# A change to a kernel

A Trainium2 kernel in Tile for eight cores. Each change is traced through the code before it is run; then its result is given, and at the end why.

## The inputs

From the reference program:

~~~python
kernel_name = 'mk_metaformer_d1_conv_nchw768_r4_2f63f2'
_drawn_inputs = setup_float32
def setup_float32(seed: int=0):
    np.random.seed(seed)
    _w = jnp.asarray
    def _rec_inputs():
        import jax
        import jax.numpy as jnp
        _gk = jax.random.key(0)
        x = -0.0002221 + 1 * jax.random.normal(jax.random.fold_in(_gk, 1), (8, 192, 16, 16), jnp.float32)
        return x
    x = _rec_inputs()
    def _L0_conv_setup():
        import jax, jax.numpy as jnp
        import numpy as np
        K = 7
        PAD = K // 2
        EPS = 1e-12
        def _offsets():
            offs = []
            offs += [(i, i) for i in range(K)]
            offs += [(i, K // 2) for i in range(K)]
            offs += [(i, K - 1 - i) for i in range(K)]
            offs += [(K // 2, i) for i in range(K)]
            return offs
        key = jax.random.key(0)
        k1, k2, k3 = jax.random.split(key, 3)
        B, C, H, W = (8, 192, 16, 16)
        OUT_C = 192
        feature = jax.random.normal(k1, (B, C, H, W), dtype=jnp.float32)
        conv_w = jax.random.normal(k2, (OUT_C, C + 4 * K), dtype=jnp.float32) * 0.02
        conv_b = jax.random.normal(k3, (OUT_C,), dtype=jnp.float32) * 0.02
        return {'feature': feature, 'conv_w': conv_w, 'conv_b': conv_b}
    _L0_conv_all = _L0_conv_setup()
    _L0_conv_in = {k: v for k, v in _L0_conv_all.items() if k in ('conv_w', 'conv_b')}
    del _L0_conv_all
    def _L0_ffn_setup():
        import jax, jax.numpy as jnp
        import numpy as np
        E = 8
        TOP_K = 2
        CAP_RATIO = 1.2
        key = jax.random.key(0)
        k1, k2, k3, k4 = jax.random.split(key, 4)
        B, L, D, H = (2, 512, 192, 512)
        x = jax.random.normal(k1, (B, L, D), dtype=jnp.float32)
        Wg = jax.random.normal(k2, (D, E), dtype=jnp.float32) * 0.02
        W1 = jax.random.normal(k3, (E, D, 2 * H), dtype=jnp.float32) * 0.02
        W2 = jax.random.normal(k4, (E, H, D), dtype=jnp.float32) * 0.02
        return {'x': x, 'Wg': Wg, 'W1': W1, 'W2': W2}
    _L0_ffn_all = _L0_ffn_setup()
    _L0_ffn_in = {k: v for k, v in _L0_ffn_all.items() if k in ('Wg', 'W1', 'W2')}
    del _L0_ffn_all
    return {'x': x, 'L0_conv_conv_w': _L0_conv_in['conv_w'], 'L0_conv_conv_b': _L0_conv_in['conv_b'], 'L0_ffn_Wg': _L0_ffn_in['Wg'], 'L0_ffn_W1': _L0_ffn_in['W1'], 'L0_ffn_W2': _L0_ffn_in['W2']}
def setup_float32(seed=0):
    import zlib
    import numpy as np
    out = dict(_drawn_inputs(seed))
    spreads = {}
    factors = {'L0_conv_conv_b': 2.894, 'L0_ffn_Wg': 5.361, 'L0_ffn_W1': 4.639, 'L0_ffn_W2': 4.642}
    for name, (base, spread) in spreads.items():
        noise = np.random.default_rng([zlib.crc32(name.encode()), seed]).standard_normal(out[name].shape)
        drawn = base * np.exp(spread * noise) if base else spread * noise
        out[name] = jnp.asarray(drawn.astype(out[name].dtype))
    for name, factor in factors.items():
        out[name] = (out[name] * factor).astype(out[name].dtype)
    return out
def setup_inputs():
    return {k: jnp.asarray(v).astype(jnp.bfloat16) for k, v in setup_float32(0).items()}
~~~

## The kernel

This version passes the check below.

~~~python
import ml_dtypes
import numpy as np
import concourse.bass as bass
from concourse import mybir
from concourse.libnrt import PhysicalAddress, get_dma_mask_from_physical, logical_to_physical_core_id
F32 = mybir.dt.float32
BF16 = mybir.dt.bfloat16
U32 = mybir.dt.uint32
ALU = mybir.AluOpType
ACTF = mybir.ActivationFunctionType
POOL = mybir.EngineType.Pool
SP = mybir.EngineType.SP
ORDERED = {SP, mybir.EngineType.PE, mybir.EngineType.DVE, mybir.EngineType.Activation, POOL}
B, C, HW = 8, 192, 256
E, H = 8, 512
CAP = 307
PAD = 52
S = 96
GROUPS = [list(range(8))]
def input_shard_spec():
    return {"x": (("core_a", "core_b", "hbm"), None, None, None)}
def offsets():
    K = 7
    o = [(i, i) for i in range(K)] + [(i, 3) for i in range(K)]
    o += [(i, K - 1 - i) for i in range(K)] + [(3, i) for i in range(K)]
    return [(r - 3, c - 3) for r, c in o]
def valid_table():
    t = np.zeros((128, 2, 28), np.float32)
    for blk in range(2):
        for p in range(128):
            h, w = divmod(blk * 128 + p, 16)
            for k, (dr, dc) in enumerate(offsets()):
                t[p, blk, k] = 0 <= h + dr < 16 and 0 <= w + dc < 16
    return t.reshape(128, 56)
def kernel(tc, ins, outs):
    nc = tc.nc
    x, out = ins["x"], outs[0]
    cw_d, cb_d = ins["L0_conv_conv_w"], ins["L0_conv_conv_b"]
    wg_d, w1_d, w2_d = ins["L0_ffn_Wg"], ins["L0_ffn_W1"], ins["L0_ffn_W2"]
    rank_d = nc.dram_tensor("rank_d", [E, 256], BF16)
    wt_d = nc.dram_tensor("wt_d", [256, E], BF16)
    vt_d = nc.inline_tensor(valid_table(), name="valid_tab")
    before = 2.0 * (np.arange(8)[:, None] < np.arange(8)[None, :])
    low_d = nc.inline_tensor(np.repeat(before[:, :, None], 128, 2).astype(ml_dtypes.bfloat16), name="low_tab")
    with (
        tc.sbuf_pool(name="c", bufs=1) as cp,
        tc.sbuf_pool(name="wk", bufs=3) as wk,
        tc.psum_pool(name="ps", bufs=1) as ps,
        tc.manual_schedule(engines=ORDERED),
    ):
        def bank(i, shape, dtype, name):
            return ps.tile(shape, dtype, name=name, tag=f"b{i}")
        xc = cp.tile([96, 2, 256], BF16, name="xc")
        nc.sync.dma_start(xc[:], x[0].rearrange("(j p) h w -> p j (h w)", p=96))
        cw = cp.tile([96, 2, 221], BF16, name="cw")
        nc.scalar.dma_start(cw[:, :, 0:220], cw_d.rearrange("(j p) c -> p j c", p=96))
        wg = cp.tile([96, 2, 8], BF16, name="wg")
        nc.sync.dma_start(wg[:], wg_d.rearrange("(j p) e -> p j e", p=96))
        nc.sync.dma_start(cw[:, :, 220:221], cb_d.rearrange("(j p o) -> p j o", p=96, o=1))
        vt = cp.tile([128, 2, 28], F32, name="vt")
        nc.sync.dma_start(vt[:], vt_d[:, :].rearrange("p (b k) -> p b k", b=2))
        wA = cp.tile([128, E, 1024], BF16, name="wA")
        wB = cp.tile([128, E, 512], BF16, name="wB")
        w2 = cp.tile([128, E, 4, 192], BF16, name="w2")
        def load_1(e):
            ee = slice(e, e + 2)
            nc.sync.dma_start(wA[:, ee], w1_d[ee, 0:128, :].rearrange("e p f -> p e f"))
        def load_2(e):
            ee = slice(e, e + 2)
            for hlf in range(2):
                nc.sync.dma_start(wB[64 * hlf:64 * hlf + 64, ee],
                                  w1_d[ee, 128:192, 512 * hlf:512 * hlf + 512].rearrange("e p f -> p e f"))
        def load_3(e):
            ee = slice(e, e + 2)
            nc.sync.dma_start(w2[:, ee], w2_d[ee].rearrange("e (p b) d -> p e b d", b=4))
        for e in range(0, E - 2, 2):
            load_1(e)
            load_2(e)
            load_3(e)
        pid = nc.sync.partition_id()
        lower = cp.tile([128, 1, 128], BF16, name="lower")
        every = cp.tile([128, 16], BF16, name="every")
        spin = cp.tile([128, 3], F32, name="spin")
        nc.vector.memset(spin[:, 1:2], 1e-6)
        eps6 = spin[:, 1:2]
        nc.vector.memset(spin[0:1, 2:3], 1.0)
        nc.scalar.activation(spin[0:1, 2:3], spin[0:1, 2:3], ACTF.Abs_reciprocal_sqrt)
        shift = cp.tile([128, 128], BF16, name="shift")
        nc.vector.memset(shift[:], 1.0)
        nc.gpsimd.affine_select(shift[:], shift[:], [[-1, 128]], ALU.is_equal, 0.0, base=0, channel_multiplier=1)
        ident = shift[:]
        prods = cp.tile([96, 12, 2, PAD + 256], BF16, name="prods")
        nc.vector.memset(prods[:, :, :, 0:PAD], 0.0)
        neg1 = cp.tile([96, 96], BF16, name="neg1")
        nc.vector.memset(neg1[:], -1.0)
        cen = cp.tile([96, 96], BF16, name="cen")
        nc.vector.tensor_scalar(cen[:], ident[:96, :96], 192.0, -1.0, op0=ALU.mult, op1=ALU.add)
        ones = cp.tile([128, 256], BF16, name="ones")
        nc.vector.memset(ones[:], 1.0)
        mh = cp.tile([128, 2], F32, name="mh")
        nc.vector.memset(mh[:], -0.5)
        eps5 = cp.tile([128, 1], F32, name="eps5")
        nc.vector.memset(eps5[:], 1e-5)
        corrT = [cp.tile([29, 128], BF16, name=f"corrT{b}") for b in range(2)]
        for b in range(2):
            nc.vector.memset(corrT[b][:], 1.0)
        nc.gpsimd.memset(prods[:, :, :, PAD + 204:PAD + 256], 0.0)
        iota8 = cp.tile([128, 8], F32, name="iota8")
        nc.gpsimd.iota(iota8[:], [[1, 8]], base=0, channel_multiplier=0, allow_small_or_imprecise_dtypes=True)
        tri = cp.tile([128, 128], BF16, name="tri")
        nc.gpsimd.memset(tri[:], 2.0)
        nc.gpsimd.affine_select(tri[:], tri[:], [[1, 128]], ALU.is_ge, 0.0, base=0, channel_multiplier=-1)
        nc.gpsimd.affine_select(tri[:], tri[:], [[1, 128]], ALU.not_equal, 1.0, base=0, channel_multiplier=-1)
        twos = cp.tile([128, 128], BF16, name="twos")
        nc.gpsimd.memset(twos[:], 2.0)
        slots = cp.tile([128, S], BF16, name="slots")
        nc.gpsimd.iota(slots[:], [[2, S]], base=1, channel_multiplier=0, allow_small_or_imprecise_dtypes=True)
        slot_no = cp.tile([S, 1], F32, name="slot_no")
        nc.gpsimd.iota(slot_no[:], [[1, 1]], base=1, channel_multiplier=2, allow_small_or_imprecise_dtypes=True)
        ohs = cp.tile([128, 2, 128], BF16, name="ohs")
        for t in (lower, every, ohs):
            nc.gpsimd.memset(t[:], 0.0)
        nc.sync.dma_start(lower[0:8], low_d[:, bass.ds(pid, 1), :])
        mine = cp.tile([1, 16], BF16, name="mine")
        exchange = tc.collective(replica_groups=GROUPS, shared_outs=[every[0:8]], sems=1, stream="cnt")
        cc = exchange.__enter__()
        def spin_pe(n, i):
            idle = bank(i, [128, 256], F32, "idle")
            while n > 0:
                nc.tensor.matmul(idle[:, 0:min(n, 256)], ones[:, 0:128], ones[:, 0:min(n, 256)], start=True, stop=True)
                n -= 256
        cps = [bank(i, [96, 256], F32, f"cps{i}") for i in range(2)]
        for j in range(2):
            for i in range(2):
                nc.tensor.matmul(cps[j][:], (cen if i == j else neg1)[:], xc[:, i, :], start=(i == 0), stop=(i == 1))
        sq = cp.tile([96, 2, 256], BF16, name="sq")
        cc_ = cp.tile([96, 2, 256], BF16, name="cc_")
        for j in range(2):
            nc.scalar.activation(sq[:, j, :], cps[j][:], ACTF.Square, scale=1.0 / 192)
            nc.vector.tensor_scalar(cc_[:, j, :], cps[j][:], 1.0 / 192, None, op0=ALU.mult)
        ssq = bank(2, [96, 256], F32, "ssq")
        wps = bank(3, [96, 2, 192], BF16, "wps")
        def turn_w(oj):
            for j in range(2):
                nc.tensor.transpose(wps[:, j, 96 * oj:96 * oj + 96], cw[:, oj, 96 * j:96 * j + 96], ident[:96, :96])
        csp = bank(5, [96, 8], F32, "csp")
        wgc = cp.tile([96, 2, 9], F32, name="wgc")
        G = cp.tile([96, 2, 2, 18], BF16, name="G")
        nc.vector.memset(wgc[:, :, 8:9], -1.0 / 192)
        for j in range(2):
            nc.tensor.matmul(ssq[:], ones[:96, 0:96], sq[:, j, :], start=(j == 0), stop=(j == 1))
            turn_w(j)
            if j == 0:
                for i in range(2):
                    nc.tensor.matmul(csp[:], ones[:96, 0:96], wg[:, i, :], start=(i == 0), stop=(i == 1))
        nc.vector.scalar_tensor_tensor(wgc[:, :, 0:8], csp[:].unsqueeze(1).to_broadcast([96, 2, 8]), -1.0 / 192, wg[:],
                                       ALU.mult, ALU.add)
        qrow = cp.tile([96, 256], BF16, name="qrow")
        rrow = cp.tile([96, 256], BF16, name="rrow")
        nc.scalar.activation(qrow[:], ssq[:], ACTF.Abs_reciprocal_sqrt, scale=2.0 ** 60)
        nc.scalar.copy(G[:, 0, :, 0:9], wgc[:])
        nc.scalar.activation(rrow[:], ssq[:], ACTF.Abs_reciprocal_sqrt, bias=eps6[:96], scale=1.0 / 192)
        chat = cp.tile([96, 2, 256], BF16, name="chat")
        cr = cp.tile([96, 2, 256], BF16, name="cr")
        nc.vector.tensor_scalar(qrow[:], qrow[:], 1e15 / 2 ** 30, 2.0 ** 30, op0=ALU.min, op1=ALU.mult)
        nc.vector.tensor_tensor(G[:, 1, :, 0:9], wgc[:], G[:, 0, :, 0:9], ALU.subtract)
        nc.vector.tensor_tensor(chat[:], cc_[:], qrow[:].unsqueeze(1).to_broadcast([96, 2, 256]), ALU.mult)
        wcps = bank(4, [29, 192], BF16, "wcps")
        for oj in range(2):
            nc.tensor.transpose(wcps[:, 96 * oj:96 * oj + 96], cw[:, oj, 192:221], ident[:96, :96])
        X = [bank(i, [128, 192], F32, f"X{i}")[:] for i in (6, 7)]
        for blk in range(2):
            for j in range(2):
                nc.tensor.matmul(X[blk][:, 96 * j:96 * j + 96], xc[:, j, 128 * blk:128 * blk + 128], ident[:96, :96],
                                 start=(j == 0), stop=False, skip_group_check=True)
        R0 = bank(5, [128, 4], F32, "R0")
        for col, src in ((0, sq), (2, xc)):
            for blk in range(2):
                for j in range(2):
                    nc.tensor.matmul(R0[:, col + blk:col + blk + 1], src[:, j, 128 * blk:128 * blk + 128], ones[:96, 0:1],
                                     start=(j == 0), stop=(j == 1))
        def window(k, n0, j):
            return prods[:, k, j, PAD + n0:PAD + n0 + 128]
        offs = offsets()
        flat = [dr * 16 + dc for dr, dc in offs]
        half = [(o, s) for o, s in enumerate(flat) if s > 0]
        index = {dd: o for o, dd in enumerate(offs)}
        pooled = [2, 5, 8]
        order = [k for k in range(12) if k not in pooled]
        def product(k):
            o, s = half[k]
            eng = nc.gpsimd if k in pooled else nc.vector
            eng.tensor_tensor(prods[:, k, :, PAD:PAD + 256 - s], chat[:, :, 0:256 - s], chat[:, :, s:256], ALU.mult)
        corr = bank(1, [128, 2, 28], F32, "corr")
        def product_sums(k):
            o, s = half[k]
            neg = index[(-offs[o][0], -offs[o][1])]
            for blk in range(2):
                for col, n0 in ((o, 128 * blk), (neg, 128 * blk - s)):
                    for j in range(2):
                        nc.tensor.matmul(corr[:, blk, col:col + 1], window(k, n0, j), ones[:96, 0:1],
                                         start=(j == 0), stop=(j == 1))
        cenb = cp.tile([128, 2], BF16, name="cenb")
        def centre_sums():
            nc.tensor.matmul(corr[:, :, 3:28:7], ident, cenb[:].unsqueeze(2).to_broadcast([128, 2, 4]), start=True,
                             stop=True)
        nm = cp.tile([128, 2], F32, name="nm")
        rt = cp.tile([128, 2], F32, name="rt")
        nrm = cp.tile([128, 2], F32, name="nrm")
        for k in pooled:
            product(k)
        nc.scalar.activation(rt[:], R0[:, 0:2], ACTF.Abs_reciprocal_sqrt, bias=eps6, scale=1.0 / 192)
        Mp = bank(2, [96, 3, 9], F32, "Mp")
        for i, (c0, n) in enumerate(((0, 96), (96, 96), (192, 29))):
            for oj in range(2):
                for part in range(2):
                    nc.tensor.matmul(Mp[0:n, i, :], cw[:, oj, c0:c0 + n], G[:, part, oj, 0:9],
                                     start=(oj + part == 0), stop=(oj + part == 2))
        wcT = cp.tile([29, 192], BF16, name="wcT")
        wcg = cp.tile([29, 2, 9], BF16, name="wcg")
        nc.scalar.copy(wcT[:], wcps[:])
        nc.scalar.copy(G[:, 0, :, 9:18], Mp[:, 0:2, :])
        nc.scalar.copy(wcg[:, 0, :], Mp[0:29, 2, :])
        WT = cp.tile([96, 2, 192], BF16, name="WT")
        nc.scalar.copy(WT[:], wps[:])
        for k in order[:3]:
            product(k)
        nc.scalar.mul(nm[:], R0[:, 2:4], -1.0 / 192)
        for blk in range(2):
            nc.scalar.mul(nrm[:, blk:blk + 1], nm[:, blk:blk + 1], rt[:, blk:blk + 1])
        nc.vector.tensor_tensor(G[:, 1, :, 9:18], Mp[:, 0:2, :], G[:, 0, :, 9:18], ALU.subtract)
        nc.vector.tensor_tensor(wcg[:, 1, :], Mp[0:29, 2, :], wcg[:, 0, :], ALU.subtract)
        for k in order[3:]:
            product(k)
        nc.vector.tensor_scalar(cenb[:], R0[:, 0:2], 1e30, 1.0, op0=ALU.mult, op1=ALU.min)
        product_sums(order[0])
        product_sums(order[1])
        product_sums(pooled[0])
        product_sums(order[2])
        PQ = bank(4, [128, 2, 18], F32, "PQ")
        for blk in range(2):
            for part in range(2):
                for j in range(2):
                    nc.tensor.matmul(PQ[:, blk, :], xc[:, j, 128 * blk:128 * blk + 128], G[:, part, j, :],
                                     start=(blk + part + j == 0), stop=False, skip_group_check=True)
        wsp = bank(3, [128, 9], F32, "wsp")
        for part in range(2):
            for j in range(2):
                nc.tensor.matmul(wsp[:], ones[:96, 0:128], G[:, part, j, 9:18], start=(part + j == 0),
                                 stop=(part + j == 2))
        wsg = cp.tile([128, 9], F32, name="wsg")
        nc.scalar.copy(wsg[:], wsp[:])
        product_sums(order[3])
        product_sums(pooled[1])
        for k in order[4:7]:
            product_sums(k)
        product_sums(pooled[2])
        for k in order[7:]:
            product_sums(k)
        centre_sums()
        nc.vector.tensor_tensor(cr[:], cc_[:], rrow[:].unsqueeze(1).to_broadcast([96, 2, 256]), ALU.mult)
        rw = cp.tile([128, 2, 9], F32, name="rw")
        zr = cp.tile([128, 2, 9], F32, name="zr")
        for blk in range(2):
            nc.scalar.mul(rw[:, blk, :], wsg[:], nrm[:, blk:blk + 1])
        def conv_x_logits():
            for blk in range(2):
                nc.vector.scalar_tensor_tensor(zr[:, blk, :], PQ[:, blk, 9:18], rt[:, blk:blk + 1], rw[:, blk, :],
                                               ALU.mult, ALU.add)
        def conv_x(blk):
            for j in range(2):
                nc.tensor.matmul(X[blk], cr[:, j, 128 * blk:128 * blk + 128], WT[:, j, :], start=False, stop=False,
                                 skip_group_check=True)
        corrm = cp.tile([128, 2, 28], BF16, name="corrm")
        lgs = cp.tile([128, 2, 9], F32, name="lgs")
        mx = cp.tile([128, 2, 8], F32, name="mx")
        mi = cp.tile([128, 2, 8], U32, name="mi")
        oh = cp.tile([128, 4, 8], BF16, name="oh")
        ohv = oh[:].rearrange("p (b k) e -> p b (k e)", b=2)
        r2 = cp.tile([128, 2], F32, name="r2")
        nm2 = lgs[:, :, 8]
        dev = cp.tile([128, 2, 192], BF16, name="dev")
        ssd = cp.tile([128, 2], F32, name="ssd")
        hh = [cp.tile([128, 256], BF16, name=f"hh{b}") for b in range(2)]
        accb = cp.tile([128, 2, 192], BF16, name="accb")
        ohw = cp.tile([128, 4, 8], F32, name="ohw")
        wt = cp.tile([128, 2, 8], BF16, name="wt")
        ranks = cp.tile([128, 2, 8], F32, name="ranks")
        flag = cp.tile([1, 1], U32, name="flag")
        parts = ((0, 104), (104, 192))
        oT = [cp.tile([b - a, 256], BF16, name=f"oT{a}") for a, b in parts]
        land = [cp.tile([b - a, 8, 256], BF16, name=f"land{a}") for a, b in parts]
        pick = [cp.tile([128, 2, S], BF16, name=f"pick{e}") for e in range(E)]
        nc.vector.tensor_tensor(corrm[:], corr[:], vt[:], ALU.mult)
        cT = [bank(b, [28, 128], BF16, "cT") for b in (3, 5)]
        conv_x(0)
        for blk in range(2):
            nc.tensor.transpose(cT[blk][:], corrm[:, blk, :], ident)
        conv_x_logits()
        nc.scalar.copy(corrT[0][0:28, :], cT[0][:])
        nc.vector.tensor_copy(corrT[1][0:28, :], cT[1][:])
        conv_x(1)
        for blk in range(2):
            for part in range(2):
                nc.tensor.matmul(PQ[:, blk, 0:9], corrT[blk][:], wcg[:, part, :], start=False,
                                 stop=(blk + part == 2), skip_group_check=True)
        for blk in (1, 0):
            nc.tensor.matmul(X[blk], corrT[blk][:], wcT[:], start=False, stop=True, skip_group_check=True)
        nc.vector.tensor_tensor(lgs[:], PQ[:, :, 0:9], zr[:], ALU.add)
        nc.vector.max(mx[:, 0, :], lgs[:, 0, 0:8])
        nc.vector.max(mx[:, 1, :], lgs[:, 1, 0:8])
        for blk in (1, 0):
            nc.scalar.activation(dev[:, blk, :], X[blk], ACTF.Square, bias=nm2[:, blk:blk + 1],
                                 accum_out=ssd[:, blk:blk + 1])
        nc.scalar.activation(r2[:], ssd[:], ACTF.Abs_reciprocal_sqrt, bias=eps5[:], scale=1.0 / 192)
        for blk in range(2):
            nc.vector.max_index(mi[:, blk, :], mx[:, blk, :], lgs[:, blk, 0:8])
        nc.vector.tensor_tensor(oh[:], iota8[:].unsqueeze(1).to_broadcast([128, 4, 8]),
                                mi[:, :, 0:2].rearrange("p b (k o) -> p b k o", o=1).to_broadcast([128, 2, 2, 8]),
                                ALU.is_equal)
        nc.vector.tensor_scalar(hh[1][:, 0:192], X[1], nm2[:, 1:2], None, op0=ALU.add)
        nc.gpsimd.tensor_tensor(ohs[:, :, 0:8], oh[:, 0::2, :], oh[:, 1::2, :], ALU.add)
        spin_pe(700, 0)
        rks = bank(1, [128, 2, 8], F32, "rks")
        first = True
        for blk in range(2):
            for kk in range(2):
                for mat, src in ((tri, blk),) + (((twos, 0),) if blk else ()):
                    nc.tensor.matmul(rks[:, blk, :], mat[:], ohv[:, src, 8 * kk:8 * kk + 8], start=first, stop=True,
                                     skip_group_check=True)
                    first = False
        rkt = bank(3, [128, 272], F32, "rkt")
        cntp = rkt[0:1, 256:272]
        rkT = cp.tile([E, 256], BF16, name="rkT")
        rb = cp.tile([S, E, 256], BF16, name="rb")
        for b in range(2):
            nc.tensor.matmul(rkt[:, 256:272], ones[:, 0:128], ohv[:, b, :], start=(b == 0), stop=(b == 1), skip_group_check=True)
        spin_pe(100, 0)
        for blk in range(2):
            for mat, src in ((tri, blk),) + (((twos, 0),) if blk else ()):
                nc.tensor.matmul(rkt[:, 128 * blk:128 * blk + 128], ohs[:, src, :], mat[:], start=False, stop=True,
                                 skip_group_check=True)
        def pick_slots(e, eng, rr=ranks):
            for blk in (1, 0):
                eng.tensor_scalar(pick[e][:, blk, :], slots[:], rr[:, blk, e:e + 1], r2[:, blk:blk + 1],
                                  op0=ALU.is_equal, op1=ALU.mult)
        nc.gpsimd.tensor_copy(hh[1][:, 192:256], hh[1][:, 128:192])
        pick_slots(0, nc.vector, rks)
        nc.vector.tensor_copy(ranks[:], rks[:])
        pick_slots(1, nc.vector, rks)
        pick_slots(2, nc.vector, rks)
        nc.scalar.activation(hh[0][:, 0:192], X[0], ACTF.Identity, bias=nm2[:, 0:1])
        nc.scalar.copy(hh[0][:, 192:256], hh[0][:, 128:192])
        nc.scalar.copy(mine[:], cntp)
        nc.scalar.copy(rkT[:], rkt[0:E, 0:256])
        (recv,) = cc.sems
        inc = cc.remote_dma_broadcast_einops(every[0:8], mine[:], remote_sem=recv, repeat="R p f -> S (R p) f")
        cc.wait_inc(recv, inc, acquire=[every[0:8]])
        exchange.__exit__(None, None, None)
        nc.sync.dma_start(rank_d[:, :], rkT[:])
        load_1(E - 2)
        nc.sync.dma_start(rb[:], rank_d[:, :].unsqueeze(0).to_broadcast([S, E, 256]))
        n8 = cp.tile([1, 8], F32, name="n8")
        nc.vector.tensor_tensor(n8[:], mine[:, 0:8], mine[:, 8:16], ALU.add)
        pick_slots(4, nc.gpsimd)
        def route_weights():
            dd = cp.tile([128, 2], F32, name="dd")
            nc.gpsimd.tensor_tensor(dd[:], mx[:, :, 0], mx[:, :, 1], ALU.subtract)
            nc.gpsimd.tensor_tensor(dd[:], dd[:], r2[:], ALU.mult)
            th = cp.tile([128, 2, 1], F32, name="th")
            nc.scalar.activation(th[:, :, 0], dd[:], ACTF.Tanh, scale=0.5)
            w12 = cp.tile([128, 2, 2, 1], F32, name="w12")
            nc.gpsimd.tensor_scalar(w12[:, :, 0, :], th[:], 0.5, 0.5, op0=ALU.mult, op1=ALU.add)
            nc.gpsimd.tensor_scalar(w12[:, :, 1, :], th[:], -0.5, 0.5, op0=ALU.mult, op1=ALU.add)
            nc.gpsimd.tensor_tensor(ohw[:], oh[:], w12[:].rearrange("p b k o -> p (b k) o").to_broadcast([128, 4, 8]),
                                    ALU.mult)
        wtb = cp.tile([S, 256, E], BF16, name="wtb")
        def count():
            pos = bank(7, [128, 2, 16], F32, "pos")
            for blk in range(2):
                for mat, src in ((tri, blk),) + (((twos, 0),) if blk else ()):
                    nc.tensor.matmul(pos[:, blk, :], mat[:], ohv[:, src, :], start=(blk == src == 0), stop=False,
                                     skip_group_check=True)
            for blk in range(2):
                nc.tensor.matmul(pos[:, blk, :], lower[:, 0, :], every[:], start=False, stop=True,
                                 skip_group_check=True)
            return pos
        def capacity(pos):
            kw = cp.tile([128, 2, 16], F32, name="kw")
            nc.vector.scalar_tensor_tensor(kw[:], pos[:], float(2 * CAP - 1),
                                           ohw[:].rearrange("p (b k) e -> p b (k e)", b=2), ALU.is_le, ALU.mult)
            nc.vector.tensor_tensor(wt[:], kw[:, :, 0:8], kw[:, :, 8:16], ALU.add)
            nc.sync.dma_start(wt_d[:, :].rearrange("(b p) e -> p b e", p=128), wt[:])
            load_2(E - 2)
            nc.sync.dma_start(wtb[:], wt_d[:, :].unsqueeze(0).to_broadcast([S, 256, E]))
            load_3(E - 2)
        acts, ups, sgs, xg, yss = {}, {}, {}, {}, {}
        outp = {}
        def gather(*ee, i=2, copy=nc.vector.tensor_copy, xp=None, then=lambda: None):
            if xp is None:
                xp = bank(i, [128, len(ee), 2, S], F32, "xp")[:]
            for k, e in enumerate(ee):
                for j in range(2):
                    for blk in (1, 0):
                        nc.tensor.matmul(xp[:, k, j, :], hh[blk][:, 128 * j:128 * j + 128], pick[e][:, blk, :],
                                         start=(blk == 1), stop=(blk == 0))
            then()
            t = wk.tile([128, len(ee), 2, S], BF16, name="xg", tag=f"xg{len(ee)}", bufs=4 if len(ee) == 1 else 2)
            copy(t[:], xp)
            for k, e in enumerate(ee):
                xg[e] = t[:, k]
        def up_a(g, u, a, x, h0=0, h1=4):
            for hb in range(h0, h1):
                for o, dst in ((0, g), (512, u)):
                    nc.tensor.matmul(dst[:, hb - h0, :], a[:, o + hb:o + 512:4], x[:, 0, :], start=(hb == h0), stop=False,
                                     skip_group_check=True)
        def up_b(g, u, b, x, h0=0, h1=4):
            for hb in range(h0, h1):
                for hlf, dst in ((1, u), (0, g)):
                    pp = slice(64 * hlf, 64 * hlf + 64)
                    nc.tensor.matmul(dst[:, hb - h0, :], b[pp, hb:512:4], x[pp, 1, :], start=False, stop=(hb == h1 - 1),
                                     tile_position=(64 * hlf, 0), skip_group_check=True)
        def A(e):
            i = e % 3
            ups[e] = bank(i, [128, 4, S], F32, "g"), bank(3 + i, [128, 4, S], F32, "u")
            up_a(*ups[e], wA[:, e], xg[e])
        def Bs(e):
            up_b(*ups[e], wB[:, e], xg[e])
            sgs[e] = wk.tile([128, 4, S], BF16, name="sg", tag="sg", bufs=4)
            nc.scalar.activation(sgs[e][:], ups[e][1][:], ACTF.Silu)
        def mult(e):
            acts[e] = wk.tile([128, 4, S], BF16, name="act", tag="act", bufs=5)
            nc.vector.tensor_tensor(acts[e][:], ups[e][0][:], sgs[e][:], ALU.mult)
        def down(e, i, c0=0, c1=192, copy=nc.scalar.copy):
            cols = slice(c0, c1)
            y = bank(i, [S, c1 - c0], F32, "y")
            for hb in range(4):
                nc.tensor.matmul(y[:], acts[e][:, hb, :], w2[:, e, hb, cols], start=(hb == 0), stop=(hb == 3))
            if c0 == 0:
                yss[e] = wk.tile([S, 192], BF16, name="ys", tag="ys", bufs=8)
            copy(yss[e][:, cols], y[:])
        put = cp.tile([S, E, 256], BF16, name="put")
        def weights(e0, e1):
            return wtb[:, :, e0:e1].rearrange("s n e -> s e n")
        here = cp.tile([S, E, 256], BF16, name="here")
        def find_tokens(e0, e1):
            nc.vector.tensor_scalar(here[:, e0:e1, :], rb[:, e0:e1, :], slot_no[:], None, op0=ALU.is_equal)
        def slots_to_tokens(eng, e0, e1):
            eng.tensor_tensor(put[:, e0:e1, :], here[:, e0:e1, :], weights(e0, e1), ALU.mult)
        xT = [cp.tile([b - a, 256], BF16, name=f"xT{a}") for a, b in parts]
        def turn_x(tp):
            for j, (a, b) in enumerate(parts):
                for blk in range(2):
                    nc.tensor.transpose(tp[0:b - a, 256 * j + 128 * blk:256 * j + 128 * blk + 128], accb[:, blk, a:b],
                                        ident)
        def copy_x(tp):
            for j, (a, b) in enumerate(parts):
                nc.vector.tensor_copy(xT[j][:], tp[0:b - a, 256 * j:256 * j + 256])
        def scatter(j, *ee):
            if j not in outp:
                a, b = parts[j]
                outp[j] = bank((2, 5)[j], [b - a, 256], F32, f"outp{j}")
            for e in ee:
                nc.tensor.matmul(outp[j][:], yss[e][:, slice(*parts[j])], put[:, e, :],
                                 start=(e == 0), stop=(e == E - 1), skip_group_check=True)
        def overflow():
            wo = cp.tile([128, 2, 8], F32, name="wo")
            nc.vector.scalar_tensor_tensor(wo[:], ranks[:], float(2 * S), wt[:], ALU.is_gt, ALU.mult)
            xT = cp.tile([128, 2, 256], BF16, name="xT")
            for blk in range(2):
                hs = wk.tile([128, 256], BF16, name="hs", tag="hs", bufs=1)
                nc.vector.tensor_scalar(hs[:], hh[blk][:], r2[:, blk:blk + 1], None, op0=ALU.mult)
                xTp = bank(6, [128, 2, 128], BF16, "xTp")
                for j in range(2):
                    nc.tensor.transpose(xTp[:, j, :], hs[:, 128 * j:128 * j + 128], ident)
                nc.vector.tensor_copy(xT[:, :, 128 * blk:128 * blk + 128], xTp[:])
            with tc.For_i(0, E, 1) as ev:
                wAx = wk.tile([128, 1024], BF16, name="wAx", tag="wAx", bufs=1)
                nc.vector.tensor_copy(wAx[:], wA[:, bass.ds(ev, 1)].rearrange("p o f -> p (o f)"))
                wBx = wk.tile([128, 512], BF16, name="wBx", tag="wBx", bufs=1)
                nc.vector.tensor_copy(wBx[:], wB[:, bass.ds(ev, 1)].rearrange("p o f -> p (o f)"))
                w2x = wk.tile([128, 4, 192], BF16, name="w2x", tag="w2x", bufs=1)
                nc.vector.tensor_copy(w2x[:], w2[:, bass.ds(ev, 1)].rearrange("p o b d -> p (o b) d"))
                wx = wk.tile([128, 2], F32, name="wx", tag="wx", bufs=1)
                nc.vector.tensor_copy(wx[:], wo[:, :, bass.ds(ev, 1)].rearrange("p b o -> p (b o)"))
                for blk in range(2):
                    cols = slice(128 * blk, 128 * blk + 128)
                    act = wk.tile([128, 4, 128], BF16, name="actx", tag="actx", bufs=1)
                    for h in (0, 2):
                        g = bank(6, [128, 2, 128], F32, "gx")
                        u = bank(7, [128, 2, 128], F32, "ux")
                        up_a(g, u, wAx, xT[:, :, cols], h, h + 2)
                        up_b(g, u, wBx, xT[:, :, cols], h, h + 2)
                        sg = wk.tile([128, 2, 128], BF16, name="sgx", tag="sgx", bufs=1)
                        nc.scalar.activation(sg[:], u[:], ACTF.Silu)
                        nc.vector.tensor_tensor(act[:, h:h + 2, :], g[:], sg[:], ALU.mult)
                    y = bank(6, [128, 192], F32, "yx")
                    for hb in range(4):
                        nc.tensor.matmul(y[:], act[:, hb, :], w2x[:, hb, :], start=(hb == 0), stop=(hb == 3))
                    nc.vector.scalar_tensor_tensor(accb[:, blk, :], y[:], wx[:, blk:blk + 1], accb[:, blk, :], ALU.mult,
                                                   ALU.add)
            tpx = bank(7, [128, 512], BF16, "tpx")
            turn_x(tpx)
            copy_x(tpx)
        ov = [out[:, a:b].rearrange("b c h w -> c b (h w)") for a, b in parts]
        def give():
            with tc.collective(replica_groups=GROUPS, shared_outs=[t[:] for t in land], sems=2, stream="out") as cc:
                for arm in tc.SwitchCoreId([POOL, SP], n=128):
                    rank_ = arm.logical % 8
                    root = logical_to_physical_core_id(arm.logical - rank_, arm.node_id_4)
                    pa = PhysicalAddress.from_phys(root, node_id=arm.node_id_4)
                    mask = get_dma_mask_from_physical(arm.pa.phys, root)
                    if rank_:
                        for j in range(2):
                            cc.remote_dma(land[j][:, rank_, :], oT[j][:], remote_sem=cc.sems[j], pid=pa.pnc,
                                          routing_id=pa.rid, dma_engine_mask=mask)
                    else:
                        cc.wait_entry_barrier(synchronizes=[t[:] for t in land])
                        n = sum(get_dma_mask_from_physical(
                            logical_to_physical_core_id(arm.logical + k, arm.node_id_4), root).bit_count()
                            for k in range(1, 8))
                        for j in range(2):
                            nc.sync.dma_start(ov[j][:, 0, :], oT[j][:])
                        for j in range(2):
                            cc.wait_inc(cc.sems[j], n, acquire=[land[j][:]])
                            nc.sync.dma_start(ov[j][:, 1:8, :], land[j][:, 1:8, :])
        spin_pe(300, 0)
        nc.scalar.copy(accb[:, 0, :], X[0])
        gather(0, copy=nc.scalar.copy)
        nc.scalar.activation(spin[0:1, 2:3], spin[0:1, 2:3], ACTF.Silu)
        route_weights()
        gather(1, i=4)
        nc.vector.tensor_copy(accb[:, 1, :], X[1])
        top = cp.tile([1, 8], F32, name="top")
        nc.vector.max(top[:], n8[:])
        nc.vector.tensor_copy(flag[:], top[:, 0:1])
        pick_slots(3, nc.vector)
        pick_slots(5, nc.vector)
        pick_slots(6, nc.gpsimd)
        pick_slots(7, nc.gpsimd)
        A(0)
        gather(2)
        A(1)
        pos = count()
        Bs(0)
        Bs(1)
        capacity(pos)
        both = bank(6, [128, 2 * S + 256], F32, "both")
        tp = both[:, 2 * S:].bitcast(BF16)
        gather(3, xp=both[:, 0:2 * S].rearrange("p (k j s) -> p k j s", k=1, j=2), copy=nc.scalar.copy, then=lambda: turn_x(tp))
        mult(0)
        more = nc.values_load(flag[0:1, 0:1], min_val=0, max_val=256)
        mult(1)
        copy_x(tp)
        A(2)
        gather(4, 5, i=7, copy=nc.scalar.copy)
        A(3)
        Bs(2)
        Bs(3)
        down(0, 6)
        down(1, 7)
        mult(2)
        A(4)
        gather(6, 7, i=6, copy=nc.scalar.copy)
        mult(3)
        find_tokens(4, 8)
        find_tokens(0, 4)
        A(5)
        Bs(4)
        Bs(5)
        mult(4)
        down(2, 7)
        mult(5)
        A(6)
        for e in range(4, 8):
            slots_to_tokens(nc.gpsimd, e, e + 1)
        slots_to_tokens(nc.vector, 0, 2)
        slots_to_tokens(nc.vector, 2, 4)
        down(3, 6)
        A(7)
        Bs(6)
        Bs(7)
        c = parts[0][1]
        vcopy = nc.vector.tensor_copy
        mult(6)
        mult(7)
        down(4, 7)
        scatter(0, 0, 1)
        down(5, 6)
        scatter(0, 2, 3)
        down(6, 0, 0, c)
        down(7, 1, 0, c)
        scatter(0, 4, 5)
        scatter(1, 0)
        scatter(0, 6, 7)
        down(6, 3, c, 192)
        down(7, 4, c, 192)
        scatter(1, 1, 2, 3, 4, 5, 6, 7)
        with tc.If(more > S):
            overflow()
        for j in range(2):
            nc.vector.tensor_tensor(oT[j][:], outp[j][:], xT[j][:], ALU.add)
        give()
~~~

## The check

Each version is built for the chip and then run in the instruction-level simulator with its race detector on. The run must end, and the outputs must be finite and agree with the reference within bounds. A version can fail by a data race, a semaphore race, a deadlock, NaN or inf, wrong values, a read of memory that it has not written, or a refusal by the build. The simulator fills memory that was never written with NaN and refuses most reads of bytes that still belong to an earlier tile. Tile gives a tile its slot at its first write; tiles of one tag take their slots in the order in which the code first writes them, while other ready work may be reordered; a deadlock over slots is found when the kernel is built.

## Change 1, to the kernel above

~~~diff
--- before.py
+++ after.py
@@ -400,10 +400,10 @@
             if xp is None:
                 xp = bank(i, [128, len(ee), 2, S], F32, "xp")[:]
             for k, e in enumerate(ee):
-                for j in range(2):
-                    for blk in (1, 0):
+                for blk in (1, 0):
+                    for j in range(2):
                         nc.tensor.matmul(xp[:, k, j, :], hh[blk][:, 128 * j:128 * j + 128], pick[e][:, blk, :],
-                                         start=(blk == 1), stop=(blk == 0))
+                                         start=(k == j == 0 and blk == 1), stop=(blk == 0), skip_group_check=True)
             then()
             t = wk.tile([128, len(ee), 2, S], BF16, name="xg", tag=f"xg{len(ee)}", bufs=4 if len(ee) == 1 else 2)
             copy(t[:], xp)
@@ -456,12 +456,12 @@
         def copy_x(tp):
             for j, (a, b) in enumerate(parts):
                 nc.vector.tensor_copy(xT[j][:], tp[0:b - a, 256 * j:256 * j + 256])
-        def scatter(j, *ee):
-            if j not in outp:
-                a, b = parts[j]
-                outp[j] = bank((2, 5)[j], [b - a, 256], F32, f"outp{j}")
+        def scatter(j, h, *ee):
+            a, b = parts[j]
+            if (j, h) not in outp:
+                outp[j, h] = bank((2, 5, 6, 7)[2 * j + h], [b - a, 128], F32, "outp")
             for e in ee:
-                nc.tensor.matmul(outp[j][:], yss[e][:, slice(*parts[j])], put[:, e, :],
+                nc.tensor.matmul(outp[j, h][:], yss[e][:, a:b], put[:, e, 128 * h:128 * h + 128],
                                  start=(e == 0), stop=(e == E - 1), skip_group_check=True)
         def overflow():
             wo = cp.tile([128, 2, 8], F32, name="wo")
@@ -470,7 +470,7 @@
             for blk in range(2):
                 hs = wk.tile([128, 256], BF16, name="hs", tag="hs", bufs=1)
                 nc.vector.tensor_scalar(hs[:], hh[blk][:], r2[:, blk:blk + 1], None, op0=ALU.mult)
-                xTp = bank(6, [128, 2, 128], BF16, "xTp")
+                xTp = bank(0, [128, 2, 128], BF16, "xTp")
                 for j in range(2):
                     nc.tensor.transpose(xTp[:, j, :], hs[:, 128 * j:128 * j + 128], ident)
                 nc.vector.tensor_copy(xT[:, :, 128 * blk:128 * blk + 128], xTp[:])
@@ -487,19 +487,19 @@
                     cols = slice(128 * blk, 128 * blk + 128)
                     act = wk.tile([128, 4, 128], BF16, name="actx", tag="actx", bufs=1)
                     for h in (0, 2):
-                        g = bank(6, [128, 2, 128], F32, "gx")
-                        u = bank(7, [128, 2, 128], F32, "ux")
+                        g = bank(0, [128, 2, 128], F32, "gx")
+                        u = bank(1, [128, 2, 128], F32, "ux")
                         up_a(g, u, wAx, xT[:, :, cols], h, h + 2)
                         up_b(g, u, wBx, xT[:, :, cols], h, h + 2)
                         sg = wk.tile([128, 2, 128], BF16, name="sgx", tag="sgx", bufs=1)
                         nc.scalar.activation(sg[:], u[:], ACTF.Silu)
                         nc.vector.tensor_tensor(act[:, h:h + 2, :], g[:], sg[:], ALU.mult)
-                    y = bank(6, [128, 192], F32, "yx")
+                    y = bank(0, [128, 192], F32, "yx")
                     for hb in range(4):
                         nc.tensor.matmul(y[:], act[:, hb, :], w2x[:, hb, :], start=(hb == 0), stop=(hb == 3))
                     nc.vector.scalar_tensor_tensor(accb[:, blk, :], y[:], wx[:, blk:blk + 1], accb[:, blk, :], ALU.mult,
                                                    ALU.add)
-            tpx = bank(7, [128, 512], BF16, "tpx")
+            tpx = bank(1, [128, 512], BF16, "tpx")
             turn_x(tpx)
             copy_x(tpx)
         ov = [out[:, a:b].rearrange("b c h w -> c b (h w)") for a, b in parts]
@@ -585,19 +585,27 @@
         mult(6)
         mult(7)
         down(4, 7)
-        scatter(0, 0, 1)
+        for h in range(2):
+            scatter(0, h, 0, 1)
         down(5, 6)
-        scatter(0, 2, 3)
+        for h in range(2):
+            scatter(0, h, 2, 3)
         down(6, 0, 0, c)
         down(7, 1, 0, c)
-        scatter(0, 4, 5)
-        scatter(1, 0)
-        scatter(0, 6, 7)
+        for h in range(2):
+            scatter(0, h, 4, 5)
+        for h in range(2):
+            scatter(1, h, 0)
+        for h in range(2):
+            scatter(0, h, 6, 7)
         down(6, 3, c, 192)
         down(7, 4, c, 192)
-        scatter(1, 1, 2, 3, 4, 5, 6, 7)
+        for h in range(2):
+            scatter(1, h, 1, 2, 3, 4, 5, 6, 7)
         with tc.If(more > S):
             overflow()
         for j in range(2):
-            nc.vector.tensor_tensor(oT[j][:], outp[j][:], xT[j][:], ALU.add)
+            for h in range(2):
+                cols = slice(128 * h, 128 * h + 128)
+                nc.vector.tensor_tensor(oT[j][:, cols], outp[j, h][:], xT[j][:, cols], ALU.add)
         give()
~~~

### Trace

1. The diff, hunk by hunk.
   - `gather`: `blk` becomes the outer loop and `j` the inner. `start` is true only at `k == j == 0 and blk == 1`, and `skip_group_check=True` is added. It touches the xp banks 2, 4, 6 and 7.
   - `scatter`: gains `h`. `outp` is keyed `(j, h)`, shape `[b - a, 128]`, in banks 2, 5, 6, 7. The moving operand is `put[:, e, 128 * h:128 * h + 128]`.
   - `overflow`: xTp, gx and yx go from bank 6 to 0; ux and tpx go from bank 7 to 1.
   - Call sites: each `scatter` runs for h = 0 and 1.
   - Final add: four adds of 128 columns into `oT[j][:, cols]`.

2. `gather(0)`, one expert: xp is [128, 1, 2, 96] F32, 768 bytes, in bank 2. The issue order is now (blk1, j0, start), (blk1, j1), (blk0, j0, stop), (blk0, j1, stop). Does (blk1, j1), without start, add to stale data? The Trainium skill's PSUM page says that a starting matmul clears the written-bits of the whole 2 KiB bank on the quadrants it writes. M is 128, so all four quadrants are cleared. Columns 96 to 191 have clear bits, so (blk1, j1) overwrites them and sets the bits. The blk 0 matmuls then find set bits in both halves and add. Each half gets blk1 plus blk0, the same two terms as before.

3. Would a start still be needed per j with the new order? A second start at (blk1, j1) would clear the bits of the j0 half while its sum was open, and (blk0, j0) would then overwrite. The new condition issues no second start, so that loss does not arise.

4. `gather(4, 5, i=7)`: 2 × 192 × 4 = 1536 bytes, one bank. For k = 0 the four matmuls run as above. For k = 1, (blk1, j0) has start False; columns 192 to 287 have been untouched since the clear, so their bits are clear and they are overwritten. Columns 288 to 383 follow likewise, then blk 0 adds. `gather(6, 7, i=6)` is the same in bank 6. The stop flags fall mid-bank, which the skill says has no observable effect, and the group check is skipped.

5. `gather(3, xp=both[...])`: xp is columns 0 to 191 of a 448-column F32 tile, 1792 bytes in bank 6. `then()` runs `turn_x(tp)` after every gather matmul. Those bf16 transposes clear the bits of the bank, but no gather sum is open by then, and only bits change, not data. The transposes fill F32 columns 192 to 447, outside xp. No sum is harmed.

6. Do the reordered reads come before their writers? The operands are the same `hh[blk]` and `pick[e]` tiles; blk 1 still leads, and `hh[0]` and every pick are written earlier in the text. Tile tracks each access, so this closes on those dependencies.

7. `scatter` shapes: `yss[e][:, a:b]` is [96, 104] or [96, 88]; `put[:, e, 0:128]` or `[:, e, 128:256]` is [96, 128]. The output [104, 128] or [88, 128] F32 is 512 bytes per partition, inside one bank. Contraction is 96 on both operands and both start at partition 0.

8. Accumulation per key. Key (0, h) receives e = 0, 1, then 2, 3, then 4, 5, then 6, 7; key (1, h) receives 0, then 1 to 7. Start is at e = 0 only, and each key owns a bank, so could h = 1's start clear h = 0's bits? Banks 2 and 5 differ, as do 6 and 7. Eight terms each, none twice.

9. Bank 2 and bank 5 handover. The first write is `scatter(0, h, 0, 1)`, after `down(4, 7)`. Bank 5 is now taken earlier than before. Its last tile is the u of `A(5)`, since 5 % 3 = 2 gives banks 2 and 5. That u is read by Silu in `Bs(5)` and g by `mult(5)`, both well above. No later text uses bank 2 or 5: `A(6)` has 0 and 3, `A(7)` has 1 and 4, and the split downs use 0, 1, 3 and 4.

10. Bank 6 and bank 7 handover. Their first outp write is `scatter(1, h, 0)`. The last earlier tiles are y of `down(5, 6)` and y of `down(4, 7)`, each copied by ScalarE before that text. Does any tile of tag b6 or b7 get written after outp while outp still waits for the final add? `down(6, 3, c, 192)` and `down(7, 4, c, 192)` use 3 and 4. Inside `overflow`, every old 6 and 7 must have moved: xTp, gx, ux, yx and tpx are all changed to 0 or 1. None remains, so no slot cycle forms.

11. Bank 0 and bank 1 in `overflow`. Before it, they hold y of `down(6, 0, 0, c)` and `down(7, 1, 0, c)`, each copied out by ScalarE before the `tc.If`. Within the loop, g in 0 and u in 1 are read by Silu and the multiply, then y takes 0 after the last g; tpx takes 1 after the last u. Row tiles in `up_b` still send half 1 to u and half 0 to g, in different banks.

12. Readiness of the scatter operands: `scatter(0, h, 6, 7)` reads columns 0 to 103 of ys 6 and 7, written by `down(6, 0, 0, c)` and `down(7, 1, 0, c)` above it. `scatter(1, h, 1..7)` reads columns 104 to 191, written by the two downs just above. Experts 0 to 5 have all 192 columns. All of `put` is written before the first scatter.

13. Final add: `outp[j, h][:]` is [104 or 88, 128]; `xT[j][:, cols]` and `oT[j][:, cols]` match. One PSUM input, one SBUF input, bf16 SBUF output: legal for VectorE. The two halves cover 0 to 255, and `give` reads `oT[j][:]` after both. The name `xT` is the outer list, as overflow's own xT is local. Likewise `h` and `cols` in nested functions are their own locals.

14. Weighing: no fault was followed to a failure. The riskiest new access is (blk1, j1), without start, onto columns last used by another tile; it closes on the whole-bank clear by `start=(k == j == 0 and blk == 1)`. Next is the early hold of banks 6 and 7, closed by overflow's move to 0 and 1. A pass is forecast.

Verdict before the run: it passes the check (chance of passing: 95 in 100).

### Result

The version passed the check.

## Why change 1 passed

A near version deadlocked:

~~~text
concourse.bass_interp.DeadlockException: Deadlock detected!
Tile xTp_905 (needed by I-899, BassTileConditionalBlock from kernel.py::605) is waiting for a slot of tag 'b6' of pool 'ps' (bufs=1); all of that tag's slots are held by outp_865.
If the tiles on a line above must be live at the same time, raise bufs= for their tag or give some of them another tag.
Core 0, ins I-1008, InstTensorTensor from kernel.py::610 deadlocked waiting for instruction I-1006, InstTensorCopy from kernel.py::458 to complete in instruction I-1008
[cut]
~~~

From that version to this one:

~~~diff
--- before.py
+++ after.py
@@ -471,5 +471,5 @@
                 hs = wk.tile([128, 256], BF16, name="hs", tag="hs", bufs=1)
                 nc.vector.tensor_scalar(hs[:], hh[blk][:], r2[:, blk:blk + 1], None, op0=ALU.mult)
-                xTp = bank(6, [128, 2, 128], BF16, "xTp")
+                xTp = bank(0, [128, 2, 128], BF16, "xTp")
                 for j in range(2):
                     nc.tensor.transpose(xTp[:, j, :], hs[:, 128 * j:128 * j + 128], ident)
@@ -488,6 +488,6 @@
                     act = wk.tile([128, 4, 128], BF16, name="actx", tag="actx", bufs=1)
                     for h in (0, 2):
-                        g = bank(6, [128, 2, 128], F32, "gx")
-                        u = bank(7, [128, 2, 128], F32, "ux")
+                        g = bank(0, [128, 2, 128], F32, "gx")
+                        u = bank(1, [128, 2, 128], F32, "ux")
                         up_a(g, u, wAx, xT[:, :, cols], h, h + 2)
                         up_b(g, u, wBx, xT[:, :, cols], h, h + 2)
@@ -495,10 +495,10 @@
                         nc.scalar.activation(sg[:], u[:], ACTF.Silu)
                         nc.vector.tensor_tensor(act[:, h:h + 2, :], g[:], sg[:], ALU.mult)
-                    y = bank(6, [128, 192], F32, "yx")
+                    y = bank(0, [128, 192], F32, "yx")
                     for hb in range(4):
                         nc.tensor.matmul(y[:], act[:, hb, :], w2x[:, hb, :], start=(hb == 0), stop=(hb == 3))
                     nc.vector.scalar_tensor_tensor(accb[:, blk, :], y[:], wx[:, blk:blk + 1], accb[:, blk, :], ALU.mult,
                                                    ALU.add)
-            tpx = bank(7, [128, 512], BF16, "tpx")
+            tpx = bank(1, [128, 512], BF16, "tpx")
             turn_x(tpx)
             copy_x(tpx)
~~~

The riskiest place is the slot of tags `b6` and `b7`. `(2, 5, 6, 7)[2 * j + h]` puts `outp[1, 0]` in bank 6 and `outp[1, 1]` in bank 7. Both are first written at `scatter(1, h, 0)` and last read by the final add, after the `tc.If`. `ps` has `bufs=1`, so while they live no other tile of those tags can start. The final add also reads `xT[j]`, which `copy_x(tpx)` inside `overflow()` writes.

The near version kept `xTp` on bank 6 in `overflow`. Its message says tile `xTp_905` waits for tag `b6`, held by `outp_865`, and that the InstTensorTensor I-1008 waits for the InstTensorCopy I-1006. So `xTp` needed the final add to release the slot, and the add needed the copy in the block that contains `xTp`. Tile finds this at build time, so nothing reached a chip.

Here `xTp`, `gx` and `yx` use bank 0, `ux` and `tpx` bank 1. Their last earlier tiles, the y of `down(6, 0, 0, c)` and `down(7, 1, 0, c)`, are copied out before the `tc.If`. The rule comes from the message and `bufs=1`.

In the kernel before the change, `outp` held only banks 2 and 5, which `overflow` never uses.

The regrouped `gather` rests on the PSUM page's whole-bank clear.

The trace in hindsight. Steps 10 and 11 decided it: step 10 asks whether a tile of `b6` or `b7` is written while `outp` waits for the final add, and step 11 shows banks 0 and 1 are free. That is the near version's cycle. Recounted: 768 and 1536 bytes in steps 2 and 4, 1792 in step 5, 512 in step 7, and eight terms per key in step 8 all hold. The run settles that the simulator accepts the single start over several column groups in `gather`; the whole-bank clear on trn2 silicon rests on the PSUM page, and this kernel on a chip is not run.

To carry over. When accumulators are split over more PSUM tags and stay live across a conditional block, check that no tile inside the block uses those tags if their release waits for something the block writes.
